# A change to a kernel

A Trainium2 kernel in raw Bass. Each change is traced through the code before it is run; then its result is given, and at the end why.

## The inputs

From the reference program:

~~~python
kernel_name = 'mk_conv_preact_d2_conv_nchw384_5fe62c'
_drawn_inputs = setup_inputs
def setup_inputs(seed: int = 0):
    np.random.seed(seed)
    _w = jnp.asarray
    def _rec_inputs():
        import jax
        import jax.numpy as jnp
        _gk = jax.random.key(seed)
        x = -0.0001836 + 1 * jax.random.normal(jax.random.fold_in(_gk, 1), (8, 384, 128, 128), jnp.float32)
        return x
    x = _rec_inputs()
    def _L0_conv_setup():
        import jax, jax.numpy as jnp
        import numpy as np
        from jax import lax
        C = 384
        key = jax.random.key(seed)
        k1, k2 = jax.random.split(key)
        x = jax.random.normal(k1, (16, C, 128, 128), dtype=jnp.float32)
        k = jax.random.normal(k2, (C, 1, 3, 3), dtype=jnp.float32)
        return {'x': x, 'k': k}
    _L0_conv_all = _L0_conv_setup()
    _L0_conv_in = {k: v for k, v in _L0_conv_all.items() if k in ('k', )}
    del _L0_conv_all
    def _L1_conv_setup():
        import jax, jax.numpy as jnp
        import numpy as np
        STRIDE = 1
        PAD = 3
        def _dwconv(x, w, stride, pad):
            C = x.shape[1]
            return jax.lax.conv_general_dilated(x, w, window_strides=(stride, stride), padding=[(pad, pad), (pad, pad)], dimension_numbers=('NCHW', 'OIHW', 'NCHW'), feature_group_count=C)
        key = jax.random.key(seed)
        k1, k2 = jax.random.split(key)
        x = jax.random.normal(k1, (16, 384, 64, 64), dtype=jnp.float32)
        k_sz = 7
        fan_out = 1 * k_sz * k_sz
        std = np.sqrt(2.0 / fan_out).astype(np.float32)
        weight = jax.random.normal(k2, (384, 1, k_sz, k_sz), dtype=jnp.float32) * std
        return {'x': x, 'weight': weight}
    _L1_conv_all = _L1_conv_setup()
    _L1_conv_in = {k: v for k, v in _L1_conv_all.items() if k in ('weight', )}
    del _L1_conv_all
    return {
        "x": x,
        "L0_conv_k": _L0_conv_in["k"],
        "L1_conv_weight": _L1_conv_in["weight"],
    }
def setup_inputs(seed=0):
    import zlib
    import numpy as np
    out = dict(_drawn_inputs(seed))
    spreads = {}
    factors = {}
    for name, (base, spread) in spreads.items():
        noise = np.random.default_rng([zlib.crc32(name.encode()), seed]).standard_normal(out[name].shape)
        drawn = base * np.exp(spread * noise) if base else spread * noise
        out[name] = jnp.asarray(drawn.astype(out[name].dtype))
    for name, factor in factors.items():
        out[name] = (out[name] * factor).astype(out[name].dtype)
    return out
~~~

## The kernel

This version passes the check below.

~~~python
from contextlib import ExitStack
import numpy as np
import concourse.bass as bass
from concourse import mybir
F32, F16, BF16 = mybir.dt.float32, mybir.dt.float16, mybir.dt.bfloat16
ALU = mybir.AluOpType
ACT = mybir.ActivationFunctionType
AXX = mybir.AxisListType.X
P = 128
W = 128
GC = 12
NI = 4
CC = 4
CPU_ = GC // CC
RING = 4
BODY = RING * CPU_
K1, K2 = 3, 7
P1 = W + 4
O1 = 2
P2 = W + 4
O2 = 4
L1 = NI * P1
L2 = NI * P2 + 4
BL = 32
NB = P // BL
WIN = 42
HALO = 5
EDGE = 36
ZS, WS = 64.0, 256.0
EPS = 1e-5
V1P = 2 * P - 1
V1 = V1P * K1 * 2
B1 = P * K1 * 2
V2P = WIN + BL - 1
V2 = V2P * K2
B2 = BL * K2
def conv_program(nc, x, k1_in, k2_in, out):
    G = x.shape[1] // GC
    HALVES = x.shape[0] // NI
    UNITS = G * HALVES
    NCH = UNITS * CPU_
    GCH = HALVES * CPU_
    assert HALVES == 2 and NCH % BODY == 0 and NCH >= 3 * BODY
    v1_all = nc.dram_tensor("v1_all", (G, GC * V1), F16, kind="Internal").ap()
    v2h_all = nc.dram_tensor("v2h_all", (G, GC * V2), F16, kind="Internal").ap()
    v2l_all = nc.dram_tensor("v2l_all", (G, GC * V2), F16, kind="Internal").ap()
    v1_cur = nc.dram_tensor("v1_cur", (1, GC * V1), F16, kind="Internal").ap()
    v2h_cur = nc.dram_tensor("v2h_cur", (1, GC * V2), F16, kind="Internal").ap()
    v2l_cur = nc.dram_tensor("v2l_cur", (1, GC * V2), F16, kind="Internal").ap()
    rows1 = nc.dram_tensor("rows1", (GC, P, B1), F16, kind="Internal").ap()
    rows2h = nc.dram_tensor("rows2h", (GC, WIN, B2), F16, kind="Internal").ap()
    rows2l = nc.dram_tensor("rows2l", (GC, WIN, B2), F16, kind="Internal").ap()
    with ExitStack() as ctx:
        def sb(name, shape, dt):
            return ctx.enter_context(nc.sbuf_tensor(name, shape, dt))
        def sem(name):
            return ctx.enter_context(nc.semaphore(name))
        X = sb("X", [P, RING, GC, NI, W], F32)
        H1 = sb("H1", [P, 2, 2, CC, L1], F16)
        H2 = sb("H2", [P, 2, 2, CC, L2], F16)
        BT = sb("BT", [P, 2, NB, CC, L2], F16)
        Z = sb("Z", [P, NI, CC * W], F32)
        DUMP = sb("DUMP", [P, 2, CC * W], BF16)
        BAND1 = sb("BAND1", [P, GC, B1], F16)
        BAND2 = sb("BAND2", [P, GC, B2], F16)
        BN = sb("BN", [P, CPU_, NI, 6], F32)
        MQ1 = sb("MQ1", [P, NI, 2], F32)
        SS = sb("SS", [P, CPU_, NI, 2], F32)
        ST = sb("ST", [P, 2, NI, 2], F32)
        TMP = sb("TMP", [P, 2, 6, NI], F32)
        RB = sb("RB", [P, 2, 2, 2, NI], F32)
        SC = sb("SC", [P, 2, G], F32)
        ONES1 = sb("ONES1", [P, P], F32)
        ONES2 = sb("ONES2", [P, P], F32)
        PS = ctx.enter_context(nc.psum_tensor("PS", [P, 8, 512], F32))
        PA, PB = PS[:, 0:4, :], PS[:, 4:8, :]
        PST = PS[:, 7, 0:2 * NI]
        wk = X[0:G, 2:4, :, :, :].rearrange("g a b c d -> g (a b c d)")
        v1_sb = wk[:, 0:GC * V1 // 2].bitcast(F16)
        at = [GC * V1 // 2]
        def work(n):
            at[0] += n
            assert at[0] <= 2 * GC * NI * W
            return wk[:, at[0] - n:at[0]]
        NW1, NW2 = GC * K1 * K1, GC * K2 * K2
        w1_sb, w1_t = work(NW1), work(NW1)
        w2_sb, rot_a, rot_b = work(NW2), work(NW2), work(NW2)
        w2_sum = work(NW2)
        mx = work(2)
        inv = work(2)
        diag = work(2 * G)
        onesg = work(P)
        bt2 = BT[0:G, :, :, :, :].rearrange("g a b c d -> g (a b c d)")
        v2h_sb, v2l_sb = bt2[:, 0:GC * V2], bt2[:, GC * V2:2 * GC * V2]
        taps_loaded = sem("taps_loaded")
        zeroed = sem("zeroed")
        prep = sem("prep")
        scales_summed = sem("scales_summed")
        vectors_stored = sem("vectors_stored")
        blocks_zeroed = sem("blocks_zeroed")
        passed = sem("passed")
        x_loaded = [sem(f"x_loaded{r}") for r in range(RING)]
        stored = [sem(f"stored{r}") for r in range(RING)]
        gathered = [sem(f"gathered{q}") for q in range(2)]
        v1_ready, v2_ready = sem("v1_ready"), sem("v2_ready")
        rows1_cut, rows2_cut = sem("rows1_cut"), sem("rows2_cut")
        band1_loaded = [sem(f"band1_loaded{c}") for c in range(CPU_)]
        band2_loaded = [sem(f"band2_loaded{c}") for c in range(CPU_)]
        bn_done = sem("bn_done")
        mq_ready = sem("mq_ready")
        fin = [sem("fin1"), sem("fin2")]
        summed = [sem("summed1"), sem("summed2")]
        root = [sem("root1"), sem("root2")]
        normed = [sem("normed1"), sem("normed2")]
        hi_done = [sem("hi_done1"), sem("hi_done2")]
        lo_done = [sem("lo_done1"), sem("lo_done2")]
        conv1_done, conv2_done = sem("conv1_done"), sem("conv2_done")
        y_done = sem("y_done")
        squared = sem("squared")
        out_done = sem("out_done")
        PREP = 3 * (K2 + 1) + 2 * 3 + 4 + 2 * (K1 + K2) + 2
        FIN = 10
        def ring(n):
            return (n // CPU_) % RING
        def xs(n, img):
            c = n % CPU_
            return X[:, ring(n), c * CC:(c + 1) * CC, img, :]
        def part(H, n, which, img, off, pitch):
            return H[:, n % 2, which, :, off + img * pitch:off + img * pitch + W]
        def walk(eng, slot):
            for t in range(-5, BODY):
                slot(t, lambda n: n)
            with eng.Fori(1, NCH // BODY - 1) as i:
                for t in range(BODY):
                    slot(t + BODY, lambda n: n - BODY + i * BODY)
            for t in range(NCH - BODY, NCH + 6):
                slot(t, lambda n: n)
        def wait_apart(eng, semaphore, value):
            eng.wait_ge(semaphore, value)
            if not isinstance(value, int):
                eng.sem_inc(passed, 1)
        def real(n):
            return 0 <= n < NCH
        block = ctx.enter_context(nc.Block())
        @block.sync
        def _(sp):
            sp.dma_start(w1_sb, k1_in.rearrange("(g c) o i j -> g (c o i j)", c=GC)).then_inc(taps_loaded, 16)
            sp.dma_start(w2_sb, k2_in.rearrange("(g c) o i j -> g (c o i j)", c=GC)).then_inc(taps_loaded, 16)
            def cut_rows(rows, cur, length, pitch, count):
                return sp.dma_start(rows, bass.AP(cur.tensor, cur.offset + (count - 1) * pitch,
                                                  [[length, GC], [-pitch, count], [1, rows.shape[2]]]))
            def slot(t, at):
                n = t + 5
                if real(n) and n % GCH == 0:
                    g = at(n) // GCH
                    if n == 0:
                        sp.wait_ge(vectors_stored, 48)
                    else:
                        wait_apart(sp, rows1_cut, g * 16)
                    sp.dma_start(v1_cur, v1_all[bass.ds(g, 1), :]).then_inc(v1_ready, 16)
                n = t + 3
                if real(n) and n % GCH == 0:
                    g = at(n) // GCH
                    wait_apart(sp, v1_ready, g * 16 + 16)
                    if n > 0:
                        for c in range(CPU_):
                            wait_apart(sp, band1_loaded[c], g * 16)
                    cut_rows(rows1, v1_cur, V1, 2 * K1, P).then_inc(rows1_cut, 16)
                n = t + 2
                if real(n) and n % GCH < CPU_:
                    c = n % CPU_
                    g = at(n - c) // GCH
                    wait_apart(sp, rows1_cut, g * 16 + 16)
                    if n >= GCH:
                        wait_apart(sp, conv1_done, at(n) - CPU_ + 1)
                    sp.dma_start(BAND1[:, c * CC:(c + 1) * CC, :],
                                 rows1[c * CC:(c + 1) * CC, :, :].rearrange("c r k -> r c k")
                                 ).then_inc(band1_loaded[c], 16)
                n = t
                if real(n) and n % GCH == 0:
                    g = at(n) // GCH
                    if n > 0:
                        wait_apart(sp, rows2_cut, g * 32)
                    sp.dma_start(v2h_cur, v2h_all[bass.ds(g, 1), :]).then_inc(v2_ready, 16)
                    sp.dma_start(v2l_cur, v2l_all[bass.ds(g, 1), :]).then_inc(v2_ready, 16)
                n = t - 1
                if real(n) and n % GCH == 0:
                    g = at(n) // GCH
                    wait_apart(sp, v2_ready, g * 32 + 32)
                    if n > 0:
                        for c in range(CPU_):
                            wait_apart(sp, band2_loaded[c], g * 48)
                    cut_rows(rows2h, v2h_cur, V2, K2, WIN).then_inc(rows2_cut, 16)
                    cut_rows(rows2l, v2l_cur, V2, K2, WIN).then_inc(rows2_cut, 16)
                n = t - 2
                if real(n) and n % GCH < CPU_:
                    c = n % CPU_
                    g = at(n - c) // GCH
                    wait_apart(sp, rows2_cut, g * 32 + 32)
                    if n >= GCH:
                        wait_apart(sp, conv2_done, at(n) - CPU_ + 1)
                    for k, rows in enumerate((rows2h, rows2h, rows2l)):
                        sp.dma_start(BAND2[k * WIN:(k + 1) * WIN, c * CC:(c + 1) * CC, :],
                                     rows[c * CC:(c + 1) * CC, :, :].rearrange("c r k -> r c k")
                                     ).then_inc(band2_loaded[c], 16)
                n = t - 5
                if real(n):
                    c, half = n % CPU_, (n // CPU_) % HALVES
                    ch0 = (at(n - n % GCH) // GCH) * GC + c * CC
                    wait_apart(sp, out_done, at(n) + 1)
                    for img in range(NI):
                        dst = out[half * NI + img, bass.ds(ch0, CC), :, :].rearrange("c h w -> h c w")
                        sp.dma_start(dst, xs(n, img)).then_inc(stored[ring(n)], 16)
                n = t - 3
                if real(n):
                    if n < 2:
                        sp.wait_ge(blocks_zeroed, 1)
                    else:
                        wait_apart(sp, conv2_done, at(n) - 1)
                    wait_apart(sp, lo_done[1], NI * at(n) + NI)
                    q = n % 2
                    for b in range(NB):
                        lo_row = b * BL - HALO
                        if b == 0:
                            lo_row, rows = 0, EDGE
                        elif b == NB - 1:
                            lo_row, rows = P - EDGE, EDGE
                        else:
                            rows = WIN
                        r0 = lo_row - (b * BL - HALO)
                        for k, which in enumerate((0, 1, 0)):
                            sp.dma_start(BT[k * WIN + r0:k * WIN + r0 + rows, q, b, :, :],
                                         H2[lo_row:lo_row + rows, q, which, :, :]).then_inc(gathered[q], 16)
                n = t + 5
                if real(n) and n % CPU_ == 0 and n > 0:
                    u = n // CPU_
                    half = u % HALVES
                    if u == 2:
                        sp.wait_ge(vectors_stored, 48)
                    if u >= RING:
                        wait_apart(sp, stored[ring(n)], (at(n) // BODY) * (16 * NI * CPU_))
                    ch0 = (at(n - n % GCH) // GCH) * GC
                    for img in range(NI):
                        src = x[half * NI + img, bass.ds(ch0, GC), :, :].rearrange("c h w -> h c w")
                        sp.dma_start(X[:, ring(n), :, img, :], src).then_inc(x_loaded[ring(n)], 16)
            for img in range(NI):
                sp.dma_start(X[:, 0, :, img, :], x[img, 0:GC, :, :].rearrange("c h w -> h c w")
                             ).then_inc(x_loaded[0], 16)
            sp.wait_ge(prep, PREP)
            sp.dma_start(v1_all, v1_sb).then_inc(vectors_stored, 16)
            sp.dma_start(v2h_all, v2h_sb).then_inc(vectors_stored, 16)
            sp.dma_start(v2l_all, v2l_sb).then_inc(vectors_stored, 16)
            walk(sp, slot)
            for r in range(RING):
                sp.wait_ge(stored[r], NCH // BODY * 16 * NI * CPU_)
        @block.vector
        def _(dve):
            v = nc.vector
            done = [0]
            def step(ins):
                done[0] += 1
                ins.then_inc(prep, 1)
            def settle():
                dve.wait_ge(prep, done[0])
            dve.wait_ge(taps_loaded, 32)
            sq = lambda a: a.rearrange("g (c i j) -> g c i j", c=GC, i=K2)
            prev = w2_sb
            for turn in range(3):
                rot = (rot_a, rot_b, rot_a)[turn]
                for i in range(K2):
                    step(v.tensor_copy(sq(rot)[:, :, i, :], sq(prev)[:, :, :, K2 - 1 - i]))
                settle()
                step(v.tensor_tensor(w2_sum, w2_sb if turn == 0 else w2_sum, rot, ALU.add))
                settle()
                prev = rot
            for k, (w, t) in enumerate(((w1_sb, w1_t), (w2_sum, rot_b))):
                step(v.tensor_scalar(t, w, -1.0, None, ALU.mult))
                settle()
                step(v.tensor_tensor(t, t, w, ALU.max))
                settle()
                step(v.reduce_max(mx[:, k:k + 1], t, AXX))
            settle()
            step(v.tensor_scalar(mx, mx, 1e-30, None, ALU.max))
            settle()
            step(v.reciprocal(inv, mx))
            settle()
            step(v.tensor_scalar(w1_t, w1_sb, inv[:, 0:1], WS, ALU.mult, ALU.mult))
            step(v.tensor_scalar(rot_b, w2_sum, inv[:, 1:2], WS, ALU.mult, ALU.mult))
            settle()
            dve.wait_ge(zeroed, 11)
            w1v = w1_t.rearrange("g (c i j) -> g c i j", c=GC, i=K1)
            w2v = sq(rot_b)
            v1v = v1_sb.rearrange("g (c p j s) -> g c p j s", c=GC, p=V1P, j=K1)
            v2hv = v2h_sb.rearrange("g (c p j) -> g c p j", c=GC, p=V2P)
            v2lv = v2l_sb.rearrange("g (c p j) -> g c p j", c=GC, p=V2P)
            for dy in range(K1):
                step(v.tensor_copy(v1v[:, :, P - dy, :, 0], w1v[:, :, dy, :]))
            for dy in range(K2):
                step(v.tensor_copy(v2hv[:, :, WIN - K1 - dy, :], w2v[:, :, dy, :]))
            settle()
            for dy in range(K1):
                step(v.tensor_tensor(v1v[:, :, P - dy, :, 1], w1v[:, :, dy, :], v1v[:, :, P - dy, :, 0],
                                     ALU.subtract))
            for dy in range(K2):
                step(v.tensor_tensor(v2lv[:, :, WIN - K1 - dy, :], w2v[:, :, dy, :],
                                     v2hv[:, :, WIN - K1 - dy, :], ALU.subtract))
            for k in range(2):
                step(v.tensor_scalar(diag[:, k * G:(k + 1) * G], diag[:, k * G:(k + 1) * G], mx[:, k:k + 1],
                                     None, ALU.mult))
            assert done[0] == PREP
            dve.wait_ge(scales_summed, 1)
            step(v.tensor_scalar(SC[:, 0, :], PS[:, 7, 0:G], 1.0 / (ZS * WS), None, ALU.mult))
            step(v.tensor_scalar(SC[:, 1, :], PS[:, 7, G:2 * G], 0.25 / (ZS * WS), None, ALU.mult))
            settle()
            def finish(layer, u0, u):
                f, tmp, rb = fin[layer], TMP[:, layer], RB[:, layer, u0 % 2]
                mean, msq = ST[:, layer, :, 0], ST[:, layer, :, 1]
                steps = [0]
                def nxt(ins, wait=True):
                    steps[0] += 1
                    ins.then_inc(f, 1)
                    if wait:
                        dve.wait_ge(f, u * FIN + steps[0])
                dve.wait_ge(summed[layer], u + 1)
                nxt(v.tensor_copy(ST[:, layer, :, :], PST.rearrange("p (i s) -> p i s", s=2)))
                nxt(v.tensor_tensor(tmp[:, 0], mean, mean, ALU.mult))
                nxt(v.tensor_tensor(tmp[:, 1], msq, tmp[:, 0], ALU.subtract))
                nxt(v.tensor_scalar(tmp[:, 2], tmp[:, 1], 0.0, EPS, ALU.max, ALU.add))
                dve.wait_ge(root[layer], u + 1)
                nxt(v.reciprocal(tmp[:, 4], tmp[:, 3]))
                nxt(v.tensor_tensor(tmp[:, 0], tmp[:, 2], tmp[:, 4], ALU.mult))
                nxt(v.tensor_tensor(tmp[:, 1], tmp[:, 0], tmp[:, 4], ALU.mult))
                nxt(v.tensor_scalar(tmp[:, 5], tmp[:, 1], -0.5, 1.5, ALU.mult, ALU.add))
                nxt(v.scalar_tensor_tensor(rb[:, 0], tmp[:, 4], ZS, tmp[:, 5], ALU.mult, ALU.mult))
                nxt(v.scalar_tensor_tensor(rb[:, 1], mean, -1.0, rb[:, 0], ALU.mult, ALU.mult))
                assert steps[0] == FIN
            def slot(t, at):
                n = t - 5
                if real(n):
                    c = n % CPU_
                    y = X[:, ring(n), c * CC:(c + 1) * CC, :, :].rearrange("p c i w -> p (c i w)")
                    g = at(n - n % GCH) // GCH
                    dve.wait_ge(conv2_done, at(n) + 1)
                    v.scalar_tensor_tensor(y, PB.rearrange("p b w -> p (b w)"), SC[:, 1, bass.ds(g, 1)], y,
                                           ALU.mult, ALU.add).then_inc(out_done, 1)
                n = t - 3
                if real(n) and n % CPU_ == 0:
                    finish(1, n // CPU_, at(n) // CPU_)
                if real(n):
                    for img in range(NI):
                        m = NI * at(n) + img
                        dve.wait_ge(normed[1], m + 1)
                        dve.wait_ge(hi_done[1], m + 1)
                        v.tensor_tensor(part(H2, n, 1, img, O2, P2),
                                        Z[:, img, :].rearrange("p (c w) -> p c w", c=CC),
                                        part(H2, n, 0, img, O2, P2), ALU.subtract).then_inc(lo_done[1], 1)
                n = t + 1
                if real(n) and n % CPU_ == 0:
                    finish(0, n // CPU_, at(n) // CPU_)
                if real(n):
                    for img in range(NI):
                        m = NI * at(n) + img
                        dve.wait_ge(normed[0], m + 1)
                        dve.wait_ge(hi_done[0], m + 1)
                        v.tensor_tensor(part(H1, n, 1, img, O1, P1),
                                        Z[:, img, :].rearrange("p (c w) -> p c w", c=CC),
                                        part(H1, n, 0, img, O1, P1), ALU.subtract).then_inc(lo_done[0], 1)
                n = t
                if real(n):
                    c = n % CPU_
                    g = at(n - n % GCH) // GCH
                    dve.wait_ge(conv1_done, at(n) + 1)
                    for img in range(NI):
                        v.scalar_tensor_tensor(xs(n, img), PA[:, :, img * W:(img + 1) * W],
                                               SC[:, 0, bass.ds(g, 1)], xs(n, img), ALU.mult, ALU.add,
                                               accum_out=SS[:, c, img, 0:1]).then_inc(y_done, 1)
                n = t + 4
                if real(n):
                    c = n % CPU_
                    if c == 0:
                        dve.wait_ge(x_loaded[ring(n)], (at(n - n % BODY) // BODY + 1) * (16 * NI))
                    for img in range(NI):
                        v.bn_stats(BN[:, c, img, :], xs(n, img)).then_inc(bn_done, 1)
                    if c == CPU_ - 1:
                        wait_apart(dve, bn_done, NI * at(n) + NI)
                        u = at(n - c) // CPU_
                        for img in range(NI):
                            v.bn_aggr(MQ1[:, img, :], BN[:, :, img, :]).then_inc(mq_ready, 1)
                        dve.wait_ge(mq_ready, u * (NI + 2) + NI)
                        v.tensor_tensor(TMP[:, 0, 0], MQ1[:, :, 0], MQ1[:, :, 0], ALU.mult).then_inc(mq_ready, 1)
                        dve.wait_ge(mq_ready, u * (NI + 2) + NI + 1)
                        v.tensor_tensor(MQ1[:, :, 1], MQ1[:, :, 1], TMP[:, 0, 0], ALU.add).then_inc(mq_ready, 1)
            walk(dve, slot)
        @block.scalar
        def _(act):
            def normalise(layer, n, at):
                m = NI * at(n)
                for img in range(NI):
                    if layer == 1 and real(n + 3):
                        act.wait_ge(lo_done[0], m + 3 * NI + img + 1)
                    elif layer == 1:
                        act.wait_ge(lo_done[1], m - NI + img + 1)
                    elif real(n - 4):
                        act.wait_ge(lo_done[1], m - 4 * NI + img + 1)
                    elif n > 0:
                        act.wait_ge(lo_done[0], m - NI + img + 1)
                    rb = RB[:, layer, (n // CPU_) % 2]
                    nc.scalar.activation(Z[:, img, :].rearrange("p (c w) -> p c w", c=CC), xs(n, img),
                                         ACT.Identity, bias=rb[:, 1, img:img + 1],
                                         scale=rb[:, 0, img:img + 1]).then_inc(normed[layer], 1)
            def take_root(layer, u):
                act.wait_ge(fin[layer], u * FIN + 4)
                nc.scalar.activation(TMP[:, layer, 3], TMP[:, layer, 2], ACT.Sqrt).then_inc(root[layer], 1)
            def slot(t, at):
                n = t - 1
                if real(n):
                    for img in range(NI):
                        act.wait_ge(y_done, NI * at(n) + img + 1)
                        if n > 0 or img >= 2:
                            act.wait_ge(squared, NI * at(n) + img - 1)
                        nc.scalar.activation(DUMP[:, img % 2].rearrange("p (c w) -> p c w", c=CC), xs(n, img), ACT.Square,
                                             accum_out=SS[:, n % CPU_, img, 1:2]).then_inc(squared, 1)
                n = t - 3
                if real(n):
                    if n % CPU_ == 0:
                        take_root(1, at(n) // CPU_)
                        act.wait_ge(fin[1], (at(n) // CPU_) * FIN + FIN)
                    normalise(1, n, at)
                n = t + 1
                if real(n):
                    if n % CPU_ == 0:
                        take_root(0, at(n) // CPU_)
                        act.wait_ge(fin[0], (at(n) // CPU_) * FIN + FIN)
                    normalise(0, n, at)
            walk(act, slot)
        @block.gpsimd
        def _(pool):
            g = nc.gpsimd
            g.memset(v1_sb.bitcast(F32), 0.0).then_inc(zeroed, 1)
            g.memset(v2h_sb, 0.0).then_inc(zeroed, 1)
            g.memset(v2l_sb, 0.0).then_inc(zeroed, 1)
            g.memset(diag, 0.0).then_inc(zeroed, 1)
            g.memset(onesg, 1.0).then_inc(zeroed, 1)
            g.memset(ONES1[:], 1.0 / P).then_inc(zeroed, 1)
            g.memset(ONES2[:], 1.0 / (GC * P * W)).then_inc(zeroed, 1)
            g.memset(H1[:], 0.0).then_inc(zeroed, 1)
            g.memset(H2[:], 0.0).then_inc(zeroed, 1)
            pool.wait_ge(zeroed, 9)
            for k in range(2):
                d = diag[:, k * G:(k + 1) * G]
                g.affine_select(out=d, in_=d, compare_op=ALU.not_equal, fill=1.0, base=0, pattern=[[-1, G]],
                                channel_multiplier=1).then_inc(zeroed, 1)
            pool.wait_ge(vectors_stored, 48)
            g.memset(BT[:], 0.0).then_inc(blocks_zeroed, 1)
            def high_parts(layer, n, at):
                H, off, pitch = ((H1, O1, P1), (H2, O2, P2))[layer]
                u = at(n - n % CPU_) // CPU_
                wait_apart(pool, fin[layer], u * FIN + FIN)
                if n >= 2:
                    if layer == 0:
                        wait_apart(pool, conv1_done, at(n) - 1)
                    else:
                        wait_apart(pool, gathered[n % 2], ((at(n) - n % 2) // 2) * (16 * 3 * NB))
                rb = RB[:, layer, (n // CPU_) % 2]
                for img in range(NI):
                    g.tensor_scalar(part(H, n, 0, img, off, pitch), xs(n, img), rb[:, 0, img:img + 1],
                                    rb[:, 1, img:img + 1], ALU.mult, ALU.add).then_inc(hi_done[layer], 1)
            def slot(t, at):
                if real(t - 3):
                    high_parts(1, t - 3, at)
                if real(t + 1):
                    high_parts(0, t + 1, at)
            walk(pool, slot)
        @block.tensor
        def _(pe):
            mm = nc.tensor.matmul
            pe.wait_ge(zeroed, 11)
            pe.wait_ge(prep, PREP)
            mm(PS[:, 7, 0:2 * G], onesg, diag, start=True, stop=True).then_inc(scales_summed, 1)
            pe.wait_ge(prep, PREP + 2)
            def slot(t, at):
                n = t
                for ch in range(CC):
                    if ch == 2:
                        u = t - 3
                        if real(u) and u % CPU_ == 0:
                            pe.wait_ge(squared, NI * at(u) + NI * CPU_)
                            if real(t - 5):
                                pe.wait_ge(out_done, at(t - 5) + 1)
                            for c in range(CPU_):
                                last = mm(PST, ONES2[:], SS[:, c].rearrange("p i s -> p (i s)"), start=c == 0,
                                          stop=c == CPU_ - 1)
                            last.then_inc(summed[1], 1)
                        u = t + 1
                        if real(u) and u % CPU_ == 0:
                            pe.wait_ge(mq_ready, (at(u) // CPU_ + 1) * (NI + 2))
                            if real(t - 5):
                                pe.wait_ge(out_done, at(t - 5) + 1)
                            mm(PST, ONES1[:], MQ1[:].rearrange("p i s -> p (i s)"), start=True,
                               stop=True).then_inc(summed[0], 1)
                    if not real(n):
                        continue
                    c = n % CPU_
                    if ch == 0:
                        pe.wait_ge(band1_loaded[c], (at(n - n % GCH) // GCH) * 16 + 16)
                        pe.wait_ge(lo_done[0], NI * at(n) + NI)
                        if n >= 1:
                            pe.wait_ge(y_done, NI * at(n))
                    band = BAND1[:, c * CC + ch, :].rearrange("p (m j s) -> p j s m", m=P, j=K1)
                    k = 0
                    for j in range(K1):
                        for which, ws in ((0, 0), (1, 0), (0, 1)):
                            data = H1[:, n % 2, which, ch, :].rearrange("p (i q) -> p i q", i=NI)
                            last = mm(PA[:, ch, :], band[:, j, ws, :], data[:, :, O1 - 1 + j:O1 - 1 + j + W],
                                      start=k == 0, stop=k == 3 * K1 - 1)
                            k += 1
                    if ch == CC - 1:
                        last.then_inc(conv1_done, 1)
                n = t - 4
                if real(n):
                    c = n % CPU_
                    pe.wait_ge(band2_loaded[c], (at(n - n % GCH) // GCH) * 48 + 48)
                    pe.wait_ge(gathered[n % 2], ((at(n) - n % 2) // 2 + 1) * (16 * 3 * NB))
                    if n >= 1:
                        pe.wait_ge(out_done, at(n))
                    for ch in range(CC):
                        if ch == CC - 1:
                            if real(t - 3) and (t - 3) % CPU_ == 0:
                                pe.wait_ge(fin[1], (at(t - 3) // CPU_) * FIN + 1)
                            if real(t + 1) and (t + 1) % CPU_ == 0:
                                pe.wait_ge(fin[0], (at(t + 1) // CPU_) * FIN + 1)
                        band = BAND2[0:3 * WIN, c * CC + ch, :].rearrange("p (m j) -> p j m", m=BL)
                        for j in range(K2):
                            for b in range(NB):
                                rows = BT[0:3 * WIN, n % 2, b, ch, O2 - K2 // 2 + j:]
                                rows = bass.AP(rows.tensor, rows.offset, [rows.ap[0], [P2, NI], [1, W]])
                                last = mm(PB[b * BL:(b + 1) * BL, ch, :], band[:, j, :],
                                          rows, start=j == 0, stop=j == K2 - 1, tile_position=(0, b * BL))
                    last.then_inc(conv2_done, 1)
            walk(pe, slot)
def kernel(**inputs):
    import numpy as _np
    import concourse.bacc as _bacc
    from concourse import mybir as _mybir
    from concourse.bass_utils import run_bass_kernel_spmd as _run
    nc = _bacc.Bacc("TRN2", target_bir_lowering=False, num_devices=1)
    arrays, args = {}, []
    for name in ("x", "L0_conv_k", "L1_conv_weight"):
        a = _np.ascontiguousarray(inputs[name])
        arrays[f"in_{name}"] = a
        args.append(nc.dram_tensor(f"in_{name}", a.shape, _mybir.dt.from_np(a.dtype), kind="ExternalInput").ap())
    shape = tuple(inputs["x"].shape)
    args.append(nc.dram_tensor("out_y", shape, _mybir.dt.float32, kind="ExternalOutput").ap())
    conv_program(nc, *args)
    r = _run(nc, [arrays], core_ids=[0])
    return r.results[0]["out_y"]
~~~

## The check

Each version is built for the chip and then run in the instruction-level simulator with its race detector on. The run must end, and the outputs must be finite and agree with the reference within bounds. A version can fail by a data race, a semaphore race, a deadlock, NaN or inf, wrong values, a read of memory that it has not written, or a refusal by the build. The simulator fills memory that was never written with NaN and refuses most reads of bytes that still belong to an earlier tile. The race detector takes semaphore waits and drains, with what follows from them, as order. Queue order serves between TensorE's matmuls and transposes, except in the row-tile case below; on another engine it does not order a compute instruction's write after an earlier compute instruction's read, whatever the distance. It also counts as data races, when nothing orders them, two engines on one PSUM bank and 32-partition quadrant, reads included; two matmuls from different row tiles of one tiling mode into one bank and quadrant; and two Pool instructions in which different Q7 cores both read or both write the same 16 partitions, the cores being counted from each operand's start partition. A wait on an engine's compute instruction covers its earlier compute instructions. Most reads of SBUF or PSUM bytes last written under another tensor's name are refused, padding included.

## Change 1, to the kernel above

~~~diff
--- before.py
+++ after.py
@@ -28,9 +28,12 @@
 EDGE = 36
 ZS, WS = 64.0, 256.0
 EPS = 1e-5
-V1P = 2 * P - 1
+Q = 32
+QW = Q + K1 - 1
+V1P = Q + QW - 1
 V1 = V1P * K1 * 2
 B1 = P * K1 * 2
+R1 = QW * K1 * 2
 V2P = WIN + BL - 1
 V2 = V2P * K2
 B2 = BL * K2
@@ -42,14 +45,11 @@
     GCH = HALVES * CPU_
     assert HALVES == 2 and NCH % BODY == 0 and NCH >= 3 * BODY
     v1_all = nc.dram_tensor("v1_all", (G, GC * V1), F16, kind="Internal").ap()
-    v2h_all = nc.dram_tensor("v2h_all", (G, GC * V2), F16, kind="Internal").ap()
-    v2l_all = nc.dram_tensor("v2l_all", (G, GC * V2), F16, kind="Internal").ap()
+    v2_all = nc.dram_tensor("v2_all", (G, 2 * GC * V2), F16, kind="Internal").ap()
     v1_cur = nc.dram_tensor("v1_cur", (1, GC * V1), F16, kind="Internal").ap()
-    v2h_cur = nc.dram_tensor("v2h_cur", (1, GC * V2), F16, kind="Internal").ap()
-    v2l_cur = nc.dram_tensor("v2l_cur", (1, GC * V2), F16, kind="Internal").ap()
-    rows1 = nc.dram_tensor("rows1", (GC, P, B1), F16, kind="Internal").ap()
-    rows2h = nc.dram_tensor("rows2h", (GC, WIN, B2), F16, kind="Internal").ap()
-    rows2l = nc.dram_tensor("rows2l", (GC, WIN, B2), F16, kind="Internal").ap()
+    v2_cur = nc.dram_tensor("v2_cur", (1, 2 * GC * V2), F16, kind="Internal").ap()
+    rows1 = nc.dram_tensor("rows1", (GC, Q, R1), F16, kind="Internal").ap()
+    rows2 = nc.dram_tensor("rows2", (2 * GC, WIN, B2), F16, kind="Internal").ap()
     with ExitStack() as ctx:
         def sb(name, shape, dt):
             return ctx.enter_context(nc.sbuf_tensor(name, shape, dt))
@@ -75,12 +75,12 @@
         PS = ctx.enter_context(nc.psum_tensor("PS", [P, 8, 512], F32))
         PA, PB = PS[:, 0:4, :], PS[:, 4:8, :]
         PST = PS[:, 7, 0:2 * NI]
-        wk = X[0:G, 2:4, :, :, :].rearrange("g a b c d -> g (a b c d)")
+        wk = X[0:G, RING - 1, :, :, :].rearrange("g b c d -> g (b c d)")
         v1_sb = wk[:, 0:GC * V1 // 2].bitcast(F16)
         at = [GC * V1 // 2]
         def work(n):
             at[0] += n
-            assert at[0] <= 2 * GC * NI * W
+            assert at[0] <= GC * NI * W
             return wk[:, at[0] - n:at[0]]
         NW1, NW2 = GC * K1 * K1, GC * K2 * K2
         w1_sb, w1_t = work(NW1), work(NW1)
@@ -91,7 +91,8 @@
         diag = work(2 * G)
         onesg = work(P)
         bt2 = BT[0:G, :, :, :, :].rearrange("g a b c d -> g (a b c d)")
-        v2h_sb, v2l_sb = bt2[:, 0:GC * V2], bt2[:, GC * V2:2 * GC * V2]
+        v2_sb = bt2[:, 0:2 * GC * V2]
+        v2h_sb, v2l_sb = v2_sb[:, 0:GC * V2], v2_sb[:, GC * V2:2 * GC * V2]
         taps_loaded = sem("taps_loaded")
         zeroed = sem("zeroed")
         prep = sem("prep")
@@ -125,6 +126,9 @@
         def xs(n, img):
             c = n % CPU_
             return X[:, ring(n), c * CC:(c + 1) * CC, img, :]
+        def flat32(tile):
+            dims = " ".join("abcdef"[:len(tile.shape) - 1])
+            return tile[:].rearrange(f"p {dims} -> p ({dims})").bitcast(F32)
         def part(H, n, which, img, off, pitch):
             return H[:, n % 2, which, :, off + img * pitch:off + img * pitch + W]
         def walk(eng, slot):
@@ -146,15 +150,16 @@
         def _(sp):
             sp.dma_start(w1_sb, k1_in.rearrange("(g c) o i j -> g (c o i j)", c=GC)).then_inc(taps_loaded, 16)
             sp.dma_start(w2_sb, k2_in.rearrange("(g c) o i j -> g (c o i j)", c=GC)).then_inc(taps_loaded, 16)
-            def cut_rows(rows, cur, length, pitch, count):
+            def cut_rows(rows, cur, length, pitch):
+                chs, count, width = rows.shape
                 return sp.dma_start(rows, bass.AP(cur.tensor, cur.offset + (count - 1) * pitch,
-                                                  [[length, GC], [-pitch, count], [1, rows.shape[2]]]))
+                                                  [[length, chs], [-pitch, count], [1, width]]))
             def slot(t, at):
                 n = t + 5
                 if real(n) and n % GCH == 0:
                     g = at(n) // GCH
                     if n == 0:
-                        sp.wait_ge(vectors_stored, 48)
+                        sp.wait_ge(vectors_stored, 32)
                     else:
                         wait_apart(sp, rows1_cut, g * 16)
                     sp.dma_start(v1_cur, v1_all[bass.ds(g, 1), :]).then_inc(v1_ready, 16)
@@ -164,8 +169,8 @@
                     wait_apart(sp, v1_ready, g * 16 + 16)
                     if n > 0:
                         for c in range(CPU_):
-                            wait_apart(sp, band1_loaded[c], g * 16)
-                    cut_rows(rows1, v1_cur, V1, 2 * K1, P).then_inc(rows1_cut, 16)
+                            wait_apart(sp, band1_loaded[c], g * 64)
+                    cut_rows(rows1, v1_cur, V1, 2 * K1).then_inc(rows1_cut, 16)
                 n = t + 2
                 if real(n) and n % GCH < CPU_:
                     c = n % CPU_
@@ -173,35 +178,39 @@
                     wait_apart(sp, rows1_cut, g * 16 + 16)
                     if n >= GCH:
                         wait_apart(sp, conv1_done, at(n) - CPU_ + 1)
-                    sp.dma_start(BAND1[:, c * CC:(c + 1) * CC, :],
-                                 rows1[c * CC:(c + 1) * CC, :, :].rearrange("c r k -> r c k")
-                                 ).then_inc(band1_loaded[c], 16)
+                    elif n == 0:
+                        sp.wait_ge(zeroed, 9)
+                    for q in range(P // Q):
+                        m0, m1 = max(q * Q - 1, 0), min((q + 1) * Q + 1, P)
+                        k0 = (m0 - (q * Q - 1)) * 2 * K1
+                        sp.dma_start(BAND1[q * Q:(q + 1) * Q, c * CC:(c + 1) * CC, m0 * 2 * K1:m1 * 2 * K1],
+                                     rows1[c * CC:(c + 1) * CC, :, k0:k0 + (m1 - m0) * 2 * K1]
+                                     .rearrange("c r k -> r c k")).then_inc(band1_loaded[c], 16)
                 n = t
                 if real(n) and n % GCH == 0:
                     g = at(n) // GCH
                     if n > 0:
-                        wait_apart(sp, rows2_cut, g * 32)
-                    sp.dma_start(v2h_cur, v2h_all[bass.ds(g, 1), :]).then_inc(v2_ready, 16)
-                    sp.dma_start(v2l_cur, v2l_all[bass.ds(g, 1), :]).then_inc(v2_ready, 16)
+                        wait_apart(sp, rows2_cut, g * 16)
+                    sp.dma_start(v2_cur, v2_all[bass.ds(g, 1), :]).then_inc(v2_ready, 16)
                 n = t - 1
                 if real(n) and n % GCH == 0:
                     g = at(n) // GCH
-                    wait_apart(sp, v2_ready, g * 32 + 32)
+                    wait_apart(sp, v2_ready, g * 16 + 16)
                     if n > 0:
                         for c in range(CPU_):
                             wait_apart(sp, band2_loaded[c], g * 48)
-                    cut_rows(rows2h, v2h_cur, V2, K2, WIN).then_inc(rows2_cut, 16)
-                    cut_rows(rows2l, v2l_cur, V2, K2, WIN).then_inc(rows2_cut, 16)
+                    cut_rows(rows2, v2_cur, V2, K2).then_inc(rows2_cut, 16)
                 n = t - 2
                 if real(n) and n % GCH < CPU_:
                     c = n % CPU_
                     g = at(n - c) // GCH
-                    wait_apart(sp, rows2_cut, g * 32 + 32)
+                    wait_apart(sp, rows2_cut, g * 16 + 16)
                     if n >= GCH:
                         wait_apart(sp, conv2_done, at(n) - CPU_ + 1)
-                    for k, rows in enumerate((rows2h, rows2h, rows2l)):
+                    for k, which in enumerate((0, 0, 1)):
+                        r = which * GC + c * CC
                         sp.dma_start(BAND2[k * WIN:(k + 1) * WIN, c * CC:(c + 1) * CC, :],
-                                     rows[c * CC:(c + 1) * CC, :, :].rearrange("c r k -> r c k")
+                                     rows2[r:r + CC, :, :].rearrange("c r k -> r c k")
                                      ).then_inc(band2_loaded[c], 16)
                 n = t - 5
                 if real(n):
@@ -235,8 +244,9 @@
                 if real(n) and n % CPU_ == 0 and n > 0:
                     u = n // CPU_
                     half = u % HALVES
-                    if u == 2:
-                        sp.wait_ge(vectors_stored, 48)
+                    if u == RING - 1:
+                        sp.wait_ge(vectors_stored, 32)
+                        sp.wait_ge(scales_summed, 1)
                     if u >= RING:
                         wait_apart(sp, stored[ring(n)], (at(n) // BODY) * (16 * NI * CPU_))
                     ch0 = (at(n - n % GCH) // GCH) * GC
@@ -248,8 +258,7 @@
                              ).then_inc(x_loaded[0], 16)
             sp.wait_ge(prep, PREP)
             sp.dma_start(v1_all, v1_sb).then_inc(vectors_stored, 16)
-            sp.dma_start(v2h_all, v2h_sb).then_inc(vectors_stored, 16)
-            sp.dma_start(v2l_all, v2l_sb).then_inc(vectors_stored, 16)
+            sp.dma_start(v2_all, v2_sb).then_inc(vectors_stored, 16)
             walk(sp, slot)
             for r in range(RING):
                 sp.wait_ge(stored[r], NCH // BODY * 16 * NI * CPU_)
@@ -287,23 +296,24 @@
             step(v.tensor_scalar(w1_t, w1_sb, inv[:, 0:1], WS, ALU.mult, ALU.mult))
             step(v.tensor_scalar(rot_b, w2_sum, inv[:, 1:2], WS, ALU.mult, ALU.mult))
             settle()
-            dve.wait_ge(zeroed, 11)
+            dve.wait_ge(zeroed, 2)
             w1v = w1_t.rearrange("g (c i j) -> g c i j", c=GC, i=K1)
             w2v = sq(rot_b)
             v1v = v1_sb.rearrange("g (c p j s) -> g c p j s", c=GC, p=V1P, j=K1)
             v2hv = v2h_sb.rearrange("g (c p j) -> g c p j", c=GC, p=V2P)
             v2lv = v2l_sb.rearrange("g (c p j) -> g c p j", c=GC, p=V2P)
             for dy in range(K1):
-                step(v.tensor_copy(v1v[:, :, P - dy, :, 0], w1v[:, :, dy, :]))
+                step(v.tensor_copy(v1v[:, :, Q + 1 - dy, :, 0], w1v[:, :, dy, :]))
             for dy in range(K2):
                 step(v.tensor_copy(v2hv[:, :, WIN - K1 - dy, :], w2v[:, :, dy, :]))
             settle()
             for dy in range(K1):
-                step(v.tensor_tensor(v1v[:, :, P - dy, :, 1], w1v[:, :, dy, :], v1v[:, :, P - dy, :, 0],
+                step(v.tensor_tensor(v1v[:, :, Q + 1 - dy, :, 1], w1v[:, :, dy, :], v1v[:, :, Q + 1 - dy, :, 0],
                                      ALU.subtract))
             for dy in range(K2):
                 step(v.tensor_tensor(v2lv[:, :, WIN - K1 - dy, :], w2v[:, :, dy, :],
                                      v2hv[:, :, WIN - K1 - dy, :], ALU.subtract))
+            dve.wait_ge(zeroed, 5)
             for k in range(2):
                 step(v.tensor_scalar(diag[:, k * G:(k + 1) * G], diag[:, k * G:(k + 1) * G], mx[:, k:k + 1],
                                      None, ALU.mult))
@@ -437,21 +447,20 @@
         def _(pool):
             g = nc.gpsimd
             g.memset(v1_sb.bitcast(F32), 0.0).then_inc(zeroed, 1)
-            g.memset(v2h_sb, 0.0).then_inc(zeroed, 1)
-            g.memset(v2l_sb, 0.0).then_inc(zeroed, 1)
+            g.memset(v2_sb.bitcast(F32), 0.0).then_inc(zeroed, 1)
             g.memset(diag, 0.0).then_inc(zeroed, 1)
-            g.memset(onesg, 1.0).then_inc(zeroed, 1)
-            g.memset(ONES1[:], 1.0 / P).then_inc(zeroed, 1)
-            g.memset(ONES2[:], 1.0 / (GC * P * W)).then_inc(zeroed, 1)
-            g.memset(H1[:], 0.0).then_inc(zeroed, 1)
-            g.memset(H2[:], 0.0).then_inc(zeroed, 1)
-            pool.wait_ge(zeroed, 9)
+            pool.wait_ge(zeroed, 3)
             for k in range(2):
                 d = diag[:, k * G:(k + 1) * G]
                 g.affine_select(out=d, in_=d, compare_op=ALU.not_equal, fill=1.0, base=0, pattern=[[-1, G]],
                                 channel_multiplier=1).then_inc(zeroed, 1)
-            pool.wait_ge(vectors_stored, 48)
-            g.memset(BT[:], 0.0).then_inc(blocks_zeroed, 1)
+            g.memset(onesg, 1.0).then_inc(zeroed, 1)
+            g.memset(ONES1[:], 1.0 / P).then_inc(zeroed, 1)
+            g.memset(ONES2[:], 1.0 / (GC * P * W)).then_inc(zeroed, 1)
+            for whole in (BAND1, H1, H2):
+                g.memset(flat32(whole), 0.0).then_inc(zeroed, 1)
+            pool.wait_ge(vectors_stored, 32)
+            g.memset(flat32(BT), 0.0).then_inc(blocks_zeroed, 1)
             def high_parts(layer, n, at):
                 H, off, pitch = ((H1, O1, P1), (H2, O2, P2))[layer]
                 u = at(n - n % CPU_) // CPU_
@@ -502,7 +511,7 @@
                         continue
                     c = n % CPU_
                     if ch == 0:
-                        pe.wait_ge(band1_loaded[c], (at(n - n % GCH) // GCH) * 16 + 16)
+                        pe.wait_ge(band1_loaded[c], (at(n - n % GCH) // GCH) * 64 + 64)
                         pe.wait_ge(lo_done[0], NI * at(n) + NI)
                         if n >= 1:
                             pe.wait_ge(y_done, NI * at(n))
~~~

### Trace

1. The hunks, in order.
 - Constants: Q=32, QW=34, V1P=65, V1=390, R1=204. B1 stays 768.
 - DRAM: `v2_all`, `v2_cur` and `rows2` merge the high and low tensors. `rows1` becomes (12, 32, 204).
 - Workspace `wk` shrinks to ring slot 3 of X. `v2_sb` covers both halves in BT. `flat32` is new.
 - `cut_rows` takes its count and width from the destination's shape.
 - `vectors_stored` waits go from 48 to 32; `band1_loaded` goes to 64 per group; v2_ready and rows2_cut go to 16.
 - BAND1 loads become four DMAs per chunk, behind `sp.wait_ge(zeroed, 9)` at n == 0.
 - BAND2 loads index `rows2`.
 - The workspace guard moves to u == 3 and gains a wait on `scales_summed`.
 - DVE waits zeroed 2, later 5. The taps go to position `Q + 1 - dy`.
 - Pool's memsets are reordered, BAND1 is added, and the pool wait becomes 3.
 - PE waits for 64 per group.

2. Workspace. `X[0:G, RING - 1, :, :, :]` has four dims left, matching "g b c d". G = 384/12 = 32. Floats used: v1 12·390/2 = 2340; w1_sb and w1_t 216, giving 2556; four NW2 of 588, giving 4908; mx and inv 4, giving 4912; diag 64, giving 4976; onesg 128, giving 5104. The limit is 12·4·128 = 6144, so the assert holds. `v2_sb` needs 2·12·511 = 12264 halves; a BT row has 2·4·4·532 = 17024. It fits.

3. Vector and rows for conv1. The source starts at (32−1)·6 = 186. Row r, column k reads 186 − 6r + k. The largest is 186+203 = 389, inside 390; the smallest is 186−186 = 0. In bounds for each of 12 channels. Row r, block m' reads position 31−r+m'. Tap dy sits at 33−dy, so dy = 2+r−m'.

4. Does that land as the same band? Partition i = 32q+r, output m = 32q−1+m', so dy = i−m+1. The old layout had position 127−r+m with tap at 128−dy, which is dy = 1+r−m. Equal. Edges: q=0 has m0=0, m1=33, k0=6, width 198, so source columns 6..203 match destination 0..197. q=1 has m0=31, m1=65, k0=0, width 204. q=3 has m0=95, m1=128, width 198. Each partition needs only m = i−1..i+1, inside its strip. The shapes on the two sides agree, dim 0 steps one partition, and the last dim is contiguous.

5. Who writes BAND1 outside the strips? `for whole in (BAND1, H1, H2): g.memset(flat32(whole), 0.0)`. Increments of `zeroed`: v1 1, v2 2, diag 3, selects 4 and 5, onesg 6, ONES1 7, ONES2 8, BAND1 9, H1 10, H2 11. SP's 9 is exactly the BAND1 memset, and the DMAs for c=1,2 follow that wait in SP's own order. PE has `pe.wait_ge(zeroed, 11)` before any matmul. Later groups write the same columns, so the zeros stay valid. Row lengths in halves are 9216 (BAND1), 8448 (H1), 8512 (H2) and 17024 (BT), all even; the F32 bitcast divides and element alignment holds with even preceding sizes. `v2_sb` with 12264 halves is even as well.

6. Semaphore totals for BAND1. Four DMAs of 16 give 64 per chunk index and group. PE waits g·64+64; SP waits g·64 before recutting rows1. Can group g+1's increments fill a wait for group g? SP issues g+1's load only after `conv1_done` ≥ n−2, meaning chunk n−3, the last user of that slice, is done, and PE passed its wait before that. For g=1, c=0: n=6, conv1_done ≥ 4, so chunk 3 is finished. Middle g=16: n=96, wait 94, chunk 93 finished. Last group g=31, c=2: n=188, wait 186, chunk 185 finished. PE's final wait is 2048, which equals 32·64. No mixing.

7. v2 path. The cut starts at 41·7 = 287; the last element is 287+223 = 510 < 511. Channels 0..11 are high, 12..23 low, matching `v2_sb` order and `r = which * GC + c * CC`; the largest slice is 20..23. One DMA each gives v2_ready 16 and rows2_cut 16 per group; waits g·16, g·16+16 and g·16+16 match. The overwrite of `rows2` still waits all `band2_loaded[c]` for g·48, three DMAs of 16. The Trainium skill's DMA page says the full 16 means all data landed, also when fewer than 16 engines take part (24 rows), so the count stays sound.

8. `vectors_stored` now has two DMAs, total 32; SP at n==0, SP at u==3 and Pool all wait 32. No 48 of this semaphore remains.

9. Slot 3 reuse. At n=9 (t=4) SP waits both stores and `scales_summed`. Readers of the workspace: the v1 store (vectors_stored), DVE (prep PREP, waited by SP), PE's `onesg`, `diag` (scales_summed), and Pool's in-place selects on `diag` (zeroed 4 and 5). Pool's writes of onesg and diag lie below zeroed 11, which PE waited for. Slot 2 at u=2 has no workspace bytes, so dropping its guard is harmless. The test u == 3 occurs with Python n=9 in the prologue; the Fori body has n ≥ 17, so it is not missed or repeated.

10. DVE with zeroed 2: it writes v1v and v2 views, covered by memsets 1 and 2. The diag scaling follows zeroed 5, the second select. H1 and H2 are no longer covered by this wait; is a DVE write to H1 ordered after the memset? `dve.wait_ge(hi_done[0], m + 1)` waits on a Pool instruction issued after it, and that wait covers earlier Pool ones. PREP step count is unchanged.

11. Pool against itself. The old wait of 9 also followed the H1 and H2 memsets; the new one does not. Is Pool's first tensor_scalar into H1 ordered after its memset? Its first trip waits `fin[0]` ≥ 10. fin comes from DVE after `summed[0]`, from PE, which had waited zeroed 11. The chain covers both memsets. The GPSIMD page warns that consecutive Pool instructions are no barrier between cores; here the waits exist, and all operands start at partition 0. diag memset to affine_select has `pool.wait_ge(zeroed, 3)`. The BT memset follows vectors_stored 32, which follows prep, which follows zeroed 2; the store's read of BT and DVE's reads are finished too.

12. Deadlock? Pool reaches 11 waiting only for its own 3. DVE needs 2 and 5; SP's stores need PREP; PE needs 11 and PREP; SP at t=−2 needs 9; SP at t=4 needs PE's first matmul. No cycle.

13. Names in SP's slot: `for q in range(P // Q)` is overwritten by `q = n % 2` before the gathers use it. `r`, `which` and `k0` are local and assigned before use. H2 padding read by the gathers is written by the H2 memset, ordered through hi_done and lo_done[1].

14. Weighing. No fault was found. The riskiest new access is PE's read of BAND1 outside the 34-column strips, closed by the BAND1 memset at zeroed 9, SP's wait of 9 and PE's wait of 11. Next is Pool's H1 write-after-write, closed by the fin chain through PE. The forecast is a pass, with small residual doubt about the bitcast of flattened views in the build.

Verdict before the run: it passes the check (chance of passing: 90 in 100).

### Result

The version passed the check.

## Why change 1 passed

A near version failed with a data race:

~~~text
RaceCondition: Single-core race (core 0)
WRITE(X) without proper synchronization with prior op READ(X) which is PE instruction #1, but this WRITE is only synchronized with PE instructions through #0. The current op is SDMA packets on HWDGE queue of SP (qSPDynamicHW) engines 0,1,2,3,4,5,6,7,8,9,10,11,12,13,14,15 (#31 on engine 0).
Prior Instruction I-6102 :  PE Matmult wait:S[prep]>=56 out=[dt.float32@PS_set+3584:[[4096, 128], [1, 64]]] in=[dt.float32@X_set+17200:[[24576, 32], [1, 64]], dt.float32@X_set+17264:[[24576, 32], [1, 128]]] start_tensor_calc=True stop_tensor_calc=True tile_size=(32, 128) tile_position=(0, 0)  update:S[scales_summed]++1
[cut]
~~~

From that version to this one:

~~~diff
--- before.py
+++ after.py
@@ -76,10 +76,10 @@
         PA, PB = PS[:, 0:4, :], PS[:, 4:8, :]
         PST = PS[:, 7, 0:2 * NI]
-        wk = X[0:G, 2:4, :, :, :].rearrange("g a b c d -> g (a b c d)")
+        wk = X[0:G, RING - 1, :, :, :].rearrange("g b c d -> g (b c d)")
         v1_sb = wk[:, 0:GC * V1 // 2].bitcast(F16)
         at = [GC * V1 // 2]
         def work(n):
             at[0] += n
-            assert at[0] <= 2 * GC * NI * W
+            assert at[0] <= GC * NI * W
             return wk[:, at[0] - n:at[0]]
         NW1, NW2 = GC * K1 * K1, GC * K2 * K2
@@ -245,6 +245,7 @@
                     u = n // CPU_
                     half = u % HALVES
-                    if u == 2:
+                    if u == RING - 1:
                         sp.wait_ge(vectors_stored, 32)
+                        sp.wait_ge(scales_summed, 1)
                     if u >= RING:
                         wait_apart(sp, stored[ring(n)], (at(n) // BODY) * (16 * NI * CPU_))
~~~

The easiest break is reuse of X's ring slots while the preparation workspace in them is still being read. With V1 = 390, `diag` starts 4912 floats into `wk` and `onesg` 4976.

The near version began `wk` at slot 2, offset 2·6144 = 12288, so they sat at 17200 and 17264. Those are the two inputs in the message, and both lie below 18432, the end of slot 2. Its load for `u == 2` waited only for `vectors_stored`, which covers the stores and `prep`. It does not cover PE's scale matmul, which waits for `prep` itself and increments `scales_summed`. That pair is the one the message gives: WRITE(X) against READ(X) by PE instruction #1.

Here `wk = X[0:G, RING - 1, ...]` keeps slot 2 free, and the load for `u == RING - 1` adds `sp.wait_ge(scales_summed, 1)`.

That load also comes at t = 4. At t = 3 SP has already waited for `lo_done[1]`, which follows `summed[1]` from a later PE matmul, so the move orders the read too.

In the kernel before the change, v1 took 12·1530/2 = 9180 floats. That put `diag` in slot 3, where the same later chain protected it.

The deciding rule, a semaphore wait that covers the reader before the overwrite, comes from the check and the message.

The trace in hindsight. The forecast was right. Step 9 decided it: it listed the workspace's readers, including PE's read of `onesg` and `diag`, and closed that read with `scales_summed`. It did not note that the earlier `lo_done[1]` wait already orders it, which leaves its finding intact.

The recount confirms 5104 floats used of 6144, source columns 0 to 389 for conv1, a last v2 element of 510, PREP = 56, and `zeroed` reaching 9 at the BAND1 memset and 11 at H2.

The result settles the doubt about the bitcast of flattened views in the build. It also settles, for the simulator only, the reordered memsets and the BAND1 zeros. A chip run is not run.

To carry over. When a table in scratch space borrowed from a load ring shrinks, recompute which ring slot each later piece falls in. For the first load into that slot, check that its waits cover every reader, matmuls included, and not only the stores to DRAM.
